# A change to a kernel

A Trainium2 kernel in raw Bass. Each change is traced through the code before it is run; then its result is given, and at the end why.

## The inputs

From the reference program:

~~~python
kernel_name = 'mk_macaron_d1_jaxref_r4_01ad4f'
~~~

The reference program's inputs, by name, type and shape:

~~~text
L0_attn_hidden_states: float32 [2, 2048, 256]
L0_attn_Wq: float32 [512, 256]
L0_attn_bq: float32 [512]
L0_attn_Wk: float32 [512, 256]
L0_attn_bk: float32 [512]
L0_attn_Wv: float32 [512, 256]
L0_attn_bv: float32 [512]
L0_attn_Wo: float32 [256, 512]
L0_attn_bo: float32 [256]
L0_ffn_w_gate: float32 [704, 256]
L0_ffn_w_up: float32 [704, 256]
L0_ffn_w_down: float32 [256, 704]
~~~

## The kernel

This version passes the check below. Parts that the changes do not touch are left out, as marked.

~~~python
from contextlib import ExitStack
import numpy as np
import concourse.bass as bass
from concourse import mybir
F32 = mybir.dt.float32
F32R = mybir.dt.float32r
ALU = mybir.AluOpType
ACT = mybir.ActivationFunctionType
AX_X = mybir.AxisListType.X
P = 128
BLOCK = 16
SIX = 6.0
# ... lines 13 to 18 left out
def macaron_kernel(nc, x_in, wq, bq, wk, bk, wv, bv, wo, bo, w_gate, w_up, w_down, out):
# ... lines 20 to 22 left out
    B = 2
    S = T // B
    NT = T // P
    NS = S // P
    KD = D // P
# ... lines 28 to 35 left out
    NG = S // 512
    QT = 4
    NQ = NT // QT
    HQ = NQ // B
    CH = NS
# ... lines 41 to 51 left out
    with ctx:
# ... lines 53 to 79 left out
        mhalf = sb("mhalf", [P, NT])
        r_all = sb("r_all", [P, NT])
        warm = sb("warm", [P, 1])
# ... lines 83 to 121 left out
        q_hi = sb("q_hi", [P, KD, QT * P], F32R, at=att)
        q_lo = sb("q_lo", [P, KD, QT * P], F32R, at=att)
        top = sb("top", [P, QT * P], at=att)
        plain = ExitStack()
        s_ring = sb("s_ring", [P, RING, QT * P], at=plain)
        plain.close()
        sb("slots_ahead_of_xk", [P, RING - 4, QT * P], at=plain)
        xk = sb("xk", [P, NS, D], at=plain)
        plain.close()
        sb("slots_ahead_of_xn", [P, RING - 2, QT * P], at=plain)
        xn = sb("xn", [P, 4, D], at=plain)
        plain.close()
        p_lo = sb("p_lo", [P, RING, QT * P], F32R, at=att)
        p_hi = sb("p_hi", [P, PR, QT * P], F32R, at=att)
        v_hl = sb("v_hl", [P, NS, VW], F32R, at=att)
        m2 = sb("m2", [P, QT], at=att)
        mr = sb("mr", [P, QT], at=att)
        shift = sb("shift", [P, QT], at=att)
        rinv = sb("rinv", [P, QT], at=att)
# ... lines 141 to 175 left out
        gu_done, silu_done, gu_read, xn_done = sem("gu_done"), sem("silu_done"), sem("gu_read"), sem("xn_done")
# ... lines 177 to 180 left out
        T_done, hi_done, sub_done, lo_done = sem("T_done"), sem("hi_done"), sem("sub_done"), sem("lo_done")
# ... lines 182 to 184 left out
        xk_done, xk2_done, kT_done, khi_done, klo_done = (sem("xk_done"), sem("xk2_done"), sem("kT_done"),
                                                          sem("khi_done"), sem("klo_done"))
        r_done, r_std, rb_done = sem("r_done"), sem("r_std"), sem("rb_done")
        v_done, vhi_done, vlo_done, ones_set = sem("v_done"), sem("vhi_done"), sem("vlo_done"), sem("ones_set")
        q_done, qhi_done, qlo_done, xb_done = sem("q_done"), sem("qhi_done"), sem("qlo_done"), sem("xb_done")
# ... lines 190 to 192 left out
        sh_done, spread_done, diff_done, exp_done = (sem("sh_done"), sem("spread_done"), sem("diff_done"),
# ... lines 194 to 214 left out
        def number_lo(f, k):
            return (NCH - 2) * f + k + LEAD + 1
# ... lines 217 to 232 left out
        def top_bank(n):
            return bank2[:, 1, :] if n == HQ - 1 else bank5[:, 1, :]
# ... lines 235 to 269 left out
        def down_groups(c):
            return {-1: (G1, G1 + 1), 0: (G1 + 2,)}.get(c, ())
# ... lines 272 to 307 left out
        def _(pool):
            nc.gpsimd.memset(ident[:], 0.0).then_inc(ident_set, 1)
            nc.gpsimd.memset(mhalf[:], -0.5).then_inc(half_set, 1)
# ... lines 311 to 314 left out
            def inverse_std(n):
                t = slice(QT * n, QT * (n + 1))
                pool.wait_ge(stats_done, NT + QT * (n + 1))
# ... lines 318 to 320 left out
                nc.gpsimd.tensor_tensor(out=rstd[:, t], in0=var[:, t], in1=mhalf[:, t],
# ... lines 322 to 326 left out
            def group_std(g):
# ... lines 328 to 335 left out
                nc.gpsimd.tensor_tensor(out=rstd[:, q], in0=var[:, q], in1=mhalf[:, q],
# ... lines 337 to 340 left out
            def output_std(g):
# ... lines 342 to 346 left out
                nc.gpsimd.tensor_tensor(out=rstd[:, q], in0=var[:, q], in1=mhalf[:, q],
# ... lines 348 to 413 left out
            first_ffn, second_ffn = ffn_step(0), ffn_step(1)
# ... lines 415 to 427 left out
            def p_lower(n, c):
                pool.wait_ge(phi_done, CH * n + c + 1)
                nc.gpsimd.tensor_tensor(out=lower_buf(n, c), in0=score_buf(n, c), in1=upper_buf(n, c).bitcast(F32),
                                        op=ALU.subtract).then_inc(plo_done, 1)
# ... lines 432 to 435 left out
                else:
                    pool.wait_ge(xk2_done, NS)
                nc.gpsimd.tensor_tensor(out=x[:, t, :], in0=x[:, t, :], in1=bias_row[:],
                                        op=ALU.add).then_inc(xb_done, 1)
            def keys_normalised(g):
                pool.wait_ge(o_nmr, NG + g + 1)
                if g:
                    pool.wait_ge(kT_done, NG + g)
                else:
                    pool.wait_ge(pv_done, CH * (HQ - 2) + 12)
                for a in range(4):
                    t = NS + 4 * g + a
                    nc.gpsimd.tensor_scalar(out=xn[:, a, :], in0=x[:, t, :], scalar1=nmean[:, t:t + 1],
                                            scalar2=rstd[:, t:t + 1], op0=ALU.add,
                                            op1=ALU.mult).then_inc(xk2_done, 1)
            for n in range(1, NQ):
                for c in range(CH):
                    p_lower(n - 1, c)
                    if n != HQ and c in (5, 7, 9, 11):
                        add_bias(QT * (n - 1) + (c - 5) // 2)
                    if n == HQ - 1 and c == 14:
                        keys_normalised(0)
                if n == HQ:
                    for a in range(QT):
                        add_bias(QT * (n - 1) + a)
                if n == 1:
                    output_std(NG * B - 1)
                if n == HQ - 1:
# ... lines 464 to 485 stand in the diff
            for c in range(8, 12):
                second_ffn(c, c % 2)
            inverse_std(NQ - 1)
            ffn_rounds(second_ffn, 12)
        @block.vector
        def _(dve):
            def tile_statistics(t):
                if t % 8 == 0:
                    dve.wait_ge(x_in_s[t // 8 + 1], 16)
                nc.vector.bn_stats(stats[:, t, :], x[:, t, :]).then_inc(stat_set, 1)
            def group_statistics(g):
                tiles = range(4 * g, 4 * g + 4)
                q = slice(tiles[0], tiles[-1] + 1)
                dve.wait_ge(stat_set, tiles[-1] - 7)
                for t in tiles:
                    nc.vector.bn_aggr(mv[:, t, :], stats[:, t, :]).then_inc(mv_done, 1)
                dve.wait_ge(mv_done, tiles[-1] - 7)
                nc.vector.tensor_scalar(out=nmean[:, q], in0=mv[:, q, 0], scalar1=-1.0, scalar2=None,
                                        op0=ALU.mult).then_inc(g_stats, 1)
                nc.vector.tensor_scalar(out=var[:, q], in0=mv[:, q, 1], scalar1=EPS, scalar2=None,
                                        op0=ALU.add).then_inc(g_stats, 1)
            nc.vector.memset(c_up[:], INV_SIX_UP).then_inc(sixths, 1)
            nc.vector.memset(c_neg[:], -1.0 / SIX).then_inc(sixths, 1)
            dve.wait_ge(sixths, 2)
            def weight_scales(n, first, last):
                c = slice(first * HB, last * HB)
                nc.vector.tensor_reduce(out=wsm[:, 0, c], in_=blocks(wraw[:, first * I:last * I]), axis=AX_X,
                                        op=ALU.max, apply_absolute_value=True).then_inc(wc["amax"], 1)
# ... lines 514 to 555 left out
            def ffn_step(f):
                def product(t):
                    dve.wait_ge(silu_done, NT * f + t + 1)
                    dve.wait_ge(gu_done, NT * f + t + 1)
                    nc.vector.tensor_tensor(out=z[:, 0:I], in0=gu[:, I:G], in1=silu[:],
                                            op=ALU.mult).then_inc(gu_read, 1)
                def scales(k, par):
# ... lines 563 to 566 left out
                    if lo == 0:
                        dve.wait_ge(gu_read, NT * f + k + 1)
# ... lines 569 to 669 left out
            second_ffn, second_blocks, second_product, scales, to_grid, scaled = ffn_step(1)
# ... lines 671 to 694 left out
            def keys_lower(b, g):
                dve.wait_ge(khi_done, b * NG + (g + 1))
                cols = slice(g * 512, (g + 1) * 512)
                nc.vector.tensor_tensor(out=k_lo[:, :, cols], in0=keys_bank(b, g), in1=k_hi[:, :, cols].bitcast(F32),
                                        op=ALU.subtract).then_inc(klo_done, 1)
            def queries_lower(n, e):
                dve.wait_ge(qhi_done, KD * n + e + 1)
                nc.vector.scalar_tensor_tensor(out=q_lo[:, e, :], in0=query_bank(n, e), scalar=bqk[:, e:e + 1],
                                               in1=q_hi[:, e, :].bitcast(F32), op0=ALU.add,
                                               op1=ALU.subtract).then_inc(qlo_done, 1)
# ... lines 705 to 709 left out
            def running_top(n, c):
                if c == 0:
                    return
                dve.wait_ge(evac_done, CH * n + c + 1)
                if c == 1:
                    if n:
                        dve.wait_ge(topT_done, n)
                    other = score_buf(n, 0)
                else:
                    dve.wait_ge(top_done, tops(n, c) - 1)
                    other = top[:]
                nc.vector.tensor_tensor(out=top[:], in0=score_bank(c), in1=other, op=ALU.max).then_inc(top_done, 1)
# ... lines 722 to 724 left out
            def shift_of(n):
                r = r_all[:, QT * n:QT * (n + 1)]
# ... lines 727 to 732 left out
            def shifted(n, c):
                dve.wait_ge(spread_done, n + 1)
                dve.wait_ge(evac_done, CH * n + c + 1)
                p = score_buf(n, c)
                nc.vector.tensor_tensor(out=p, in0=p, in1=shift_bank, op=ALU.subtract).then_inc(diff_done, 1)
            def inverse_sum(n, a):
                nc.vector.reciprocal(rinv[:, a:a + 1], out_banks[a][:, D:D + 1]).then_inc(ri_done, 1)
            def new_x(n, a):
                t = QT * n + a
# ... lines 742 to 744 left out
            def finish(n):
                dve.wait_ge(pv_done, CH * (n + 1))
                if n:
                    dve.wait_ge(x_att, QT * n)
                dve.wait_ge(xb_done, QT * (n + 1))
                inverse_sum(n, 0)
                for a in range(1, QT):
                    inverse_sum(n, a)
                    new_x(n, a - 1)
                new_x(n, QT - 1)
            def keys_normalised(g):
                dve.wait_ge(o_nmr, NG + g + 1)
                dve.wait_ge(kT_done, NG + g)
# ... lines 758 to 770 left out
            queries_lower(0, 1)
            values_lower(0, 0)
            values_lower(0, 1)
            keys_lower(0, 2)
            values_lower(0, 2)
            for t in range(4, 8):
                row_term(t)
            keys_lower(0, 3)
            running_top(0, 1)
            values_lower(0, 3)
            running_top(0, 2)
            running_top(0, 3)
            row_term(8)
            values_lower(0, 4)
            running_top(0, 4)
            running_top(0, 5)
            row_term(9)
            running_top(0, 6)
            values_lower(0, 5)
            for c in range(7, 13):
                running_top(0, c)
                row_term(3 + c)
            row_terms_whole(0)
            running_top(0, 13)
            running_top(0, 14)
            running_top(0, 15)
            for n in range(1, NQ):
                if n == HQ:
# ... lines 799 to 823 stand in the diff
                        values_lower(1, c - 11)
                        running_top(n, c)
                    values_lower(1, 5)
                    continue
                queries_lower(n, 0)
                maximum(n - 1)
                shift_of(n - 1)
                queries_lower(n, 1)
                if n % HQ == 1:
                    values_lower(n // HQ, 6)
                    values_lower(n // HQ, 7)
                shifted(n - 1, 0)
                shifted(n - 1, 1)
                if n >= 2 and n != HQ + 1:
                    finish(n - 2)
                for c in range(CH):
                    running_top(n, c)
                    if c + 2 < CH:
                        shifted(n - 1, c + 2)
                    if n in (1, 2) and c % 2:
                        row_term(NS * 3 // 2 - VH * (2 - n) + c // 2)
                if n == 2:
                    row_terms_whole(1)
            n = NQ - 1
# ... lines 848 to 867 stand in the diff
            ffn_rounds(second_ffn, 0)
        @block.scalar
        def _(act):
            act.wait_ge(ident_done, 1)
            nc.scalar.activation(neg_ident[:], ident[:], ACT.Copy, scale=-1.0).then_inc(neg_set, 1)
            def upper_group(n):
                _, hi_dst, lo_dst, _ = groups[n]
                act.wait_ge(wc["T"], n + 1)
                nc.scalar.activation(hi_dst, group_bank(n, hi_dst), ACT.Copy).then_inc(wc["hi"], 1)
            def lower_group(n):
                _, hi_dst, lo_dst, _ = groups[n]
                act.wait_ge(wc["sub"], n + 1)
                nc.scalar.activation(lo_dst, group_bank(n, hi_dst), ACT.Copy).then_inc(wc["lo"], 1)
            def weight_abs(i):
                act.wait_ge(wc["y"], i + 1)
                if i >= 2:
                    act.wait_ge(wc["grid"], i - 1 if i < 5 else i)
                nc.scalar.activation(wabs[i % 2 if i < 4 else 0], wy[:, i % 2, :], ACT.Abs,
                                     scale=ROUND).then_inc(wc["abs"], 1)
            def x_means(g):
                q = slice(4 * g, 4 * g + 4)
                act.wait_ge(x_in_s[g], 16)
                if g:
                    act.wait_ge(x_var, 4 * g)
                for t in range(4 * g, 4 * g + 4):
                    nc.scalar.activation(xjunk[:, t % 4, :], x[:, t, :], ACT.Identity,
                                         accum_out=total[:, t:t + 1]).then_inc(x_tot, 1)
                act.wait_ge(x_tot, 4 * (g + 1))
# ... lines 896 to 947 left out
            def keys_upper(b, g):
                act.wait_ge(kT_done, b * NG + (g + 1))
                if b:
                    act.wait_ge(s_done, CH * HQ)
                nc.scalar.activation(k_hi[:, :, g * 512:(g + 1) * 512], keys_bank(b, g),
                                     ACT.Copy).then_inc(khi_done, 1)
# ... lines 954 to 957 left out
            def new_statistics(t):
                act.wait_ge(x_att, t + 1)
                statistics(t, NT + t)
            def ffn_step(f):
                def absolute(k):
                    lo, hi = part(k)
                    if lo == 0:
                        act.wait_ge(y_done, NT * f + k + 1)
                    if hi == Z:
                        act.wait_ge(yx_done, NT * f + k + LEAD + 1)
                    if f or between(k, 1 - LEAD, NT - 1):
                        act.wait_ge(grid_done, number(f, k) - 1)
                    if f and at(k, 1):
                        act.wait_ge(x_att, NT)
                    nc.scalar.activation(yabs_of(f, k, lo, hi), y[:, lo:hi], ACT.Abs, scale=ROUND).then_inc(abs_done, 1)
# ... lines 973 to 979 left out
                def chain_upper(k, par):
                    bank = bank_of(k)
                    t = slice(0, HK + 1 + KD) if hidden(k) else slice(HK, HK + KD)
                    act.wait_ge(T_done, number(f, k))
                    nc.scalar.activation(T_hi[:, par, t, :], bank[:, t, :], ACT.Copy).then_inc(hi_done, 1)
                def chain_rest(k, par):
                    bank = bank_of(k)
                    t = slice(4 if f else 0, HK + KD) if hidden(k) else slice(HK, HK + KD)
                    act.wait_ge(sub_done, number_lo(f, k))
                    last = nc.scalar.activation(T_lo[:, par, t, :], bank[:, t, :], ACT.Copy)
                    if hidden(k):
                        last = nc.scalar.activation(T_hi[HR:P, par, HK + KD, :], bank[HR:P, HK + KD, :], ACT.Copy)
                    last.then_inc(lo_done, 1)
                def silu_gate(t):
                    act.wait_ge(gate_done, NT * f + t + 1)
                    if f or between(t, 1, NT - 1):
                        act.wait_ge(gu_read, NT * f + t)
                    nc.scalar.activation(silu[:], gu[:, 0:I], ACT.Silu).then_inc(silu_done, 1)
                def normalise(t):
                    if f:
                        act.wait_ge(nmr_done, t // QT + 1)
                    else:
                        act.wait_ge(g_nmr, t // 4 + 1)
                    if f or between(t, 1, NT - 1):
                        act.wait_ge(yx_done, NT * f + t)
                    nc.scalar.activation(z[:, I:Z], x[:, t, :], ACT.Identity, scale=rstd[:, bass.ds(t, 1)],
                                         bias=nmr[:, bass.ds(t, 1)]).then_inc(xn_done, 1)
                def step(c, par):
                    measured = f == 0 and 0 <= c - 2 < NT - 2
                    extra = f == 0
                    if chain(c + 1):
                        absolute(c + 1)
                    if late(c) and chain(c):
                        chain_upper(c, par)
                    if extra and c == NT - 1:
                        keys_upper(0, 0)
# ... lines 1016 to 1020 left out
                    if c < 0:
                        silu_gate(c + 3)
                    if extra and c == 0:
                        upper_group(G1 + 2)
                    if chain(c) and not late(c):
                        chain_upper(c, par)
# ... lines 1027 to 1032 left out
                    if c >= 0 and hidden(c + 3):
                        silu_gate(c + 3)
                    if chain(c) and not late(c):
                        chain_rest(c, par)
# ... lines 1037 to 1044 left out
                    if f and 2 <= c < 2 + 2 * QT:
                        new_statistics(NT - 2 * QT + c - 2)
                    if c + 7 < NT:
                        normalise(c + 7)
# ... lines 1049 to 1052 left out
                    if extra and c == NT - 1:
                        nc.scalar.activation(warm[:], mhalf[:, 0:1], ACT.Exp)
                        bias_rows()
                return step, normalise, absolute, chain_upper, chain_rest, silu_gate
            step, normalise, absolute, chain_upper, chain_rest, silu_gate = ffn_step(0)
# ... lines 1058 to 1063 left out
            normalise(0)
# ... lines 1065 to 1069 left out
            normalise(1)
            absolute(-4)
# ... lines 1072 to 1078 left out
            chain_upper(-4, 0)
            lower_group(4)
            lower_group(5)
            chain_rest(-4, 0)
            normalise(2)
            absolute(-3)
            weight_abs(4)
            x_means(1)
            normalise(3)
            x_variances(1)
            absolute(-2)
            silu_gate(0)
            chain_upper(-3, 1)
            query_bias()
            woT_out(0)
            chain_rest(-3, 1)
            woT_out(1)
            weight_abs(5)
            normalise(4)
            ffn_rounds(step, -2)
            step2, normalise, absolute, chain_upper, chain_rest, silu_gate = ffn_step(1)
            def queries_upper(n):
                if n:
                    act.wait_ge(s_done, CH * n)
                for e in range(KD):
                    act.wait_ge(q_done, KD * n + e + 1)
                    nc.scalar.activation(q_hi[:, e, :], query_bank(n, e), ACT.Identity, bias=bqk[:, e:e + 1],
                                         scale=1.0).then_inc(qhi_done, 1)
            def values_upper(b, h):
                act.wait_ge(v_done, VH * b + h + 1)
                if b:
                    act.wait_ge(pv_done, CH * HQ)
                nc.scalar.activation(v_hl[:, 2 * h:2 * h + 2, 0:D], value_bank(h), ACT.Copy).then_inc(vhi_done, 1)
            def evacuate(n, c):
                g = CH * n + c
                act.wait_ge(s_done, g + 1)
                if g >= RING:
                    act.wait_ge(pv_done, g - RING + 1)
                if n == HQ and c < 2:
                    act.wait_ge(kT_done, B * NG)
                nc.scalar.activation(score_buf(n, c), score_bank(c), ACT.Copy).then_inc(evac_done, 1)
            def exponential(n, c):
                act.wait_ge(diff_done, CH * n + c + 1)
                p = score_buf(n, c)
                nc.scalar.activation(p, p, ACT.Exp, scale=SCALE).then_inc(exp_done, 1)
            def p_upper(n, c):
                g = CH * n + c
                act.wait_ge(exp_done, g + 1)
                if g >= PR:
                    act.wait_ge(pv_done, g - PR + 1)
                else:
                    act.wait_ge(kT_done, NG)
                nc.scalar.activation(upper_buf(n, c), score_buf(n, c), ACT.Copy).then_inc(phi_done, 1)
            act.wait_ge(x_new, NT - 1)
            act.wait_ge(x_last, 1)
            act.wait_ge(aw["bias"], 1)
            keys_upper(0, 1)
            nc.scalar.activation(v_hl[:, :, D:D + 2], mhalf[:].rearrange("p (a b) -> p a b", b=2), ACT.Copy,
                                 scale=-2.0).then_inc(ones_set, 1)
            act.wait_ge(aw["bq_s"], 2)
            queries_upper(0)
            values_upper(0, 0)
            values_upper(0, 1)
            keys_upper(0, 2)
            values_upper(0, 2)
            evacuate(0, 0)
            keys_upper(0, 3)
            evacuate(0, 1)
            values_upper(0, 3)
            evacuate(0, 2)
            evacuate(0, 3)
            values_upper(0, 4)
            evacuate(0, 4)
            evacuate(0, 5)
            evacuate(0, 6)
            values_upper(0, 5)
            for c in range(7, CH):
                evacuate(0, c)
# ... lines 1157 to 1177 stand in the diff
                    values_upper(1, 5)
                    continue
                queries_upper(n)
                if n % HQ == 1:
# ... lines 1182 to 1238 stand in the diff
        def _(pe):
            def transpose(dst, src):
                return nc.tensor.transpose(dst, src, ident[:])
            def transpose_to(dst, src, first):
                return nc.tensor.matmul(dst, lhsT=src, rhs=ident[:], is_transpose=True, start=first, stop=True,
                                        skip_group_check=True)
            pe.wait_ge(ident_done, 1)
            def product(dst, left, right, first=True):
                for j in range(KE):
                    last = nc.tensor.matmul(dst, lhsT=left[:, j, :], rhs=right[:, j, :],
                                            start=first and j == 0, stop=j == KE - 1, skip_group_check=True)
                return last
            def key_query_product():
                pe.wait_ge(qk_in, 16 * 2)
                for dt in range(KD):
                    last = product(m_bank[:, dt * D:(dt + 1) * D], wq_s[:, :, dt * P:(dt + 1) * P], wk_s, dt == 0)
                last.then_inc(aw["m"], 1)
            def key_query_lower():
                pe.wait_ge(aw["m_hi"], 1)
                nc.tensor.matmul(m_bank, lhsT=neg_ident[:], rhs=m_hi[:].rearrange("p a d -> p (a d)"), start=False,
                                 stop=True, skip_group_check=True).then_inc(aw["m_sub"], 1)
            def query_bias():
                pe.wait_ge(aw["bcast"], 1)
                bq_col = b3[:, 0, :].unsqueeze(2)
                product(bq_sum[:, 0:1], bkB, bq_col)
                for e in range(KD):
                    last = product(bq_sum[:, 1 + e:2 + e], wk_s[:, :, e * P:(e + 1) * P], bq_col)
                last.then_inc(aw["bq"], 1)
# ... lines 1267 to 1293 left out
            def transpose_group(n):
# ... lines 1295 to 1299 left out
                elif n == G1:
                    pe.wait_ge(aw["nv_lo"], 1)
                elif n == G1 + 2:
# ... lines 1303 to 1310 left out
            def gate_up(par, part):
                lo, hi = ((0, 512), (512, 1024), (1024, G))[part]
                terms = [(T, kd, w) for kd in range(KD)
                         for T, w in ((T_hi, w1_hi), (T_hi, w1_lo), (T_lo, w1_hi))]
                for n, (T, kd, w) in enumerate(terms):
                    last = nc.tensor.matmul(gu[:, lo:hi], lhsT=T[:, par, HK + kd, :], rhs=w[:, kd, lo:hi],
                                            start=n == 0, stop=n == len(terms) - 1)
                if part == 1:
                    last.then_inc(gate_done, 1)
                if part == 2:
                    last.then_inc(gu_done, 1)
# ... lines 1322 to 1332 left out
            def transpose_chain(f, c):
                pe.wait_ge(zq_done, number(f, c))
                x_cols = [(HK + kd, Z + HR - D + kd * P) for kd in range(KD)]
                cols = x_cols
                if hidden(c):
                    cols = [(n, n * P) for n in range(HK)] + x_cols + [(HK + KD, HK * P)]
                for m, (n, col) in enumerate(cols):
                    last = transpose_to(T_bank(c)[:, n // 4, (n % 4) * P:(n % 4 + 1) * P],
                                        zq[:, col:col + P], m == 0 or n == 4)
                last.then_inc(T_done, 1)
            def chain_lower(f, c, par):
                pe.wait_ge(hi_done, number(f, c))
                if hidden(c):
                    for bank in range(1 if f else 0, 2):
                        last = nc.tensor.matmul(bank2[:, bank, :], lhsT=neg_ident[:],
                                                rhs=T_hi[:, par, 4 * bank:4 * bank + 4, :],
                                                start=False, stop=True, skip_group_check=True)
                else:
                    last = nc.tensor.matmul(bank2[:, 1, P:3 * P], lhsT=neg_ident[:],
                                            rhs=T_hi[:, par, HK:HK + KD, :],
                                            start=False, stop=True, skip_group_check=True)
                last.then_inc(sub_done, 1)
            def ffn_step(f):
                def step(c, par):
                    gated = c + 3 < NT
                    extra = f == 0
                    pe.wait_ge(lo_done, number_lo(f, c) - 1)
                    if extra and c == -1:
                        value_output_lower()
                    if gated:
                        pe.wait_ge(gu_read, NT * f + c + 3)
                        gate_up(1 - par, 0)
                    if gated and c < 0:
                        gate_up(1 - par, 1)
                        gate_up(1 - par, 2)
# ... lines 1368 to 1381 left out
                    if gated and c >= 0:
                        gate_up(1 - par, 1)
                    if extra and c == NT - 3:
                        pe.wait_ge(gu_read, NT)
                        key_bias_row()
                    chain_lower(f, c, par)
# ... lines 1388 to 1393 left out
                    if gated and c >= 0:
                        gate_up(1 - par, 2)
                    if hidden(c):
# ... lines 1397 to 1401 left out
                        pe.wait_ge(lo_done, number_lo(f, c))
# ... lines 1403 to 1405 left out
                def last_two():
                    pe.wait_ge(gu_read, NT * (f + 1))
# ... lines 1408 to 1422 left out
            def transpose_keys(b, g):
                if b:
                    pe.wait_ge(xk2_done, 4 * (g + 1))
                else:
                    pe.wait_ge(xk_done, 4 * (g + 1))
                to = keys_bank(b, g)
                for kd in range(KD):
                    for a in range(4):
                        last = transpose(to[:, kd, a * P:(a + 1) * P], keys_input(b, g, a)[:, kd * P:(kd + 1) * P])
                last.then_inc(kT_done, 1)
# ... lines 1433 to 1452 left out
            chain_lower(0, -4, 0)
            pe.wait_ge(wc["lo"], G1)
            pe.wait_ge(aw["m_lo"], 1)
            pe.wait_ge(lo_done, number_lo(0, -4))
            for columns in range(3):
                gate_up(0, columns)
# ... lines 1459 to 1461 left out
            chain_lower(0, -3, 1)
# ... lines 1463 to 1465 left out
            def queries(n):
                b, g = n // HQ, n % HQ
                pe.wait_ge(klo_done, b * NG + g + 1)
                if n == 0:
                    pe.wait_ge(x_last, 1)
                elif n == HQ:
                    pe.wait_ge(m_done, HQ)
                else:
                    pe.wait_ge(top_done, tops(n - 1, CH - 2))
                cols = slice(g * QT * P, (g + 1) * QT * P)
# ... lines 1476 to 1482 left out
            def values(b, h):
                pe.wait_ge(klo_done, b * NG + h // 2 + 1)
                if h >= 2:
                    pe.wait_ge(vlo_done, VH * b + h - 1)
                elif b:
                    pe.wait_ge(x_att, NS)
                elif h:
# ... lines 1490 to 1499 left out
            def scores(n, c):
                pe.wait_ge(qlo_done, KD * (n + 1))
                pe.wait_ge(klo_done, NG + NG if n >= HQ else c // 4 + 1)
                if c == 1 and n and n != HQ:
                    pe.wait_ge(m_done, n)
                if c >= 2:
                    pe.wait_ge(evac_done, CH * n + c - 1)
                if c >= 3:
                    pe.wait_ge(top_done, tops(n, c - 2))
                t = slice(c * P, (c + 1) * P)
                terms = [(kk, q, kd) for kd in range(KD)
                         for kk, q in ((k_hi, q_hi), (k_hi, q_lo), (k_lo, q_hi))]
                for i, (kk, q, kd) in enumerate(terms):
                    last = nc.tensor.matmul(score_bank(c), lhsT=kk[:, kd, t], rhs=q[:, kd, :],
                                            start=i == 0, stop=i == len(terms) - 1)
                last.then_inc(s_done, 1)
            def transpose_top(n):
                pe.wait_ge(top_done, tops(n, CH - 1))
                for a in range(QT):
                    last = transpose_to(top_bank(n)[:, a * P:(a + 1) * P], top[:, a * P:(a + 1) * P], a == 0)
                last.then_inc(topT_done, 1)
            def spread_shift(n):
                pe.wait_ge(sh_done, n + 1)
                if n:
                    pe.wait_ge(diff_done, CH * n)
                else:
                    pe.wait_ge(klo_done, NG)
                for a in range(QT):
                    last = transpose_to(shift_bank[:, a * P:(a + 1) * P],
                                        shift[:, a:a + 1].to_broadcast([P, P]), a == 0)
                last.then_inc(spread_done, 1)
            def weighted_values(n, c):
                g = CH * n + c
                pe.wait_ge(plo_done, g + 1)
                if c == 0 and n % HQ == 0:
                    pe.wait_ge(vlo_done, VH * (n // HQ + 1))
                    if n == 0:
                        pe.wait_ge(ones_set, 1)
                for a in range(QT):
                    if c == 0 and n:
                        pe.wait_ge(x_att, QT * (n - 1) + a + 1)
                    q = slice(a * P, (a + 1) * P)
                    o = out_banks[a]
                    hi, lo = upper_buf(n, c), lower_buf(n, c)
                    nc.tensor.matmul(o[:, 0:D + 2], lhsT=hi[:, q], rhs=v_hl[:, c, 0:D + 2],
                                     start=c == 0, stop=False, skip_group_check=True)
                    nc.tensor.matmul(o[:, 0:D], lhsT=hi[:, q], rhs=v_hl[:, c, D + 2:],
                                     start=False, stop=False, skip_group_check=True)
                    last = nc.tensor.matmul(o[:, 0:D + 2], lhsT=lo[:, q], rhs=v_hl[:, c, 0:D + 2],
                                            start=False, stop=c == CH - 1, skip_group_check=True)
                last.then_inc(pv_done, 1)
            queries(0)
            values(0, 0)
            values(0, 1)
            pe.wait_ge(aw["rows_s"], 2)
            transpose_keys(0, 2)
            values(0, 2)
            scores(0, 0)
            pe.wait_ge(klo_done, 2)
            transpose_keys(0, 3)
            scores(0, 1)
            values(0, 3)
            scores(0, 2)
            scores(0, 3)
            values(0, 4)
            scores(0, 4)
            scores(0, 5)
            scores(0, 6)
            values(0, 5)
            for c in range(7, CH):
                scores(0, c)
            queries(1)
            transpose_top(0)
            values(0, 6)
            spread_shift(0)
            values(0, 7)
# ... lines 1576 to 1590 stand in the diff
                        values(1, c - 11)
                        scores(n, c)
                    values(1, 5)
                    queries(n + 1)
                    transpose_top(n)
                    values(1, 6)
# ... lines 1597 to 1603 stand in the diff
                        weighted_values(n - 2, CH - 1)
# ... lines 1605 to 1615 stand in the diff
                    queries(n + 1)
                    transpose_top(n)
                    weighted_values(n - 1, CH - 3)
                    spread_shift(n)
                    weighted_values(n - 1, CH - 2)
            n = NQ - 1
# ... lines 1622 to 1664 stand in the diff
        'L0_attn_bv', 'L0_attn_Wo', 'L0_attn_bo', 'L0_ffn_w_gate', 'L0_ffn_w_up', 'L0_ffn_w_down']
def kernel(**inputs):
    import concourse.bacc as _bacc
    from concourse.bass_utils import run_bass_kernel_spmd as _run
    nc = _bacc.Bacc("TRN2", target_bir_lowering=False, num_devices=1)
    arrays, args = {}, []
    for name in _INS:
        a = np.ascontiguousarray(inputs[name])
        if a.ndim == 3:
            a = a.reshape(-1, a.shape[-1])
        arrays[f"in_{name}"] = a
        args.append(nc.dram_tensor(f"in_{name}", a.shape, mybir.dt.from_np(a.dtype), kind="ExternalInput").ap())
    out = nc.dram_tensor("out_0", arrays[f"in_{_INS[0]}"].shape, F32, kind="ExternalOutput").ap()
    macaron_kernel(nc, *args, out)
    r = _run(nc, [arrays], core_ids=[0])
    return r.results[0]["out_0"].reshape(np.shape(inputs[_INS[0]]))
~~~

## The check

Each version is built for the chip and then run in the instruction-level simulator with its race detector on. The run must end, and the outputs must be finite and agree with the reference within bounds. A version can fail by a data race, a semaphore race, a deadlock, NaN or inf, wrong values, a read of memory that it has not written, or a refusal by the build. The simulator fills memory that was never written with NaN and refuses most reads of bytes that still belong to an earlier tile. The race detector takes semaphore waits and drains, with what follows from them, as order. Queue order serves between TensorE's matmuls and transposes, except in the row-tile case below; on another engine it does not order a compute instruction's write after an earlier compute instruction's read, whatever the distance. It also counts as data races, when nothing orders them, two engines on one PSUM bank and 32-partition quadrant, reads included; two matmuls from different row tiles of one tiling mode into one bank and quadrant; and two Pool instructions in which different Q7 cores both read or both write the same 16 partitions, the cores being counted from each operand's start partition. A wait on an engine's compute instruction covers its earlier compute instructions. Most reads of SBUF or PSUM bytes last written under another tensor's name are refused, padding included.

## Change 1, to the kernel above

~~~diff
--- before.py
+++ after.py
@@ -464,22 +464,22 @@
                     keys_normalised(1)
                 if n >= 3:
                     inverse_std(n - 3)
+            p_lower(NQ - 1, 0)
             second_ffn(-5, 1)
-            p_lower(NQ - 1, 0)
-            p_lower(NQ - 1, 1)
+            for c in range(1, 10):
+                p_lower(NQ - 1, c)
             second_ffn(-4, 0)
-            for c in range(2, 7):
-                p_lower(NQ - 1, c)
             inverse_std(NQ - 3)
-            for c in range(7, 11):
-                p_lower(NQ - 1, c)
+            p_lower(NQ - 1, 10)
+            p_lower(NQ - 1, 11)
+            second_ffn(-3, 1)
+            p_lower(NQ - 1, 12)
+            second_ffn(-2, 0)
+            p_lower(NQ - 1, 13)
             for a in range(QT):
                 add_bias(QT * (NQ - 1) + a)
-            second_ffn(-3, 1)
-            p_lower(NQ - 1, 11)
-            second_ffn(-2, 0)
-            for c in range(12, CH):
-                p_lower(NQ - 1, c)
+            p_lower(NQ - 1, 14)
+            p_lower(NQ - 1, 15)
             for c in range(-1, 8):
                 second_ffn(c, c % 2)
             inverse_std(NQ - 2)
@@ -799,25 +799,31 @@
                     maximum(n - 1)
                     shift_of(n - 1)
                     keys_lower(1, 0)
-                    shifted(n - 1, 0)
+                    for c in range(3):
+                        shifted(n - 1, c)
                     finish(n - 2)
                     queries_lower(n, 0)
                     queries_lower(n, 1)
-                    shifted(n - 1, 1)
-                    shifted(n - 1, 2)
+                    shifted(n - 1, 3)
+                    shifted(n - 1, 4)
                     keys_normalised(2)
                     keys_lower(1, 1)
-                    shifted(n - 1, 3)
-                    shifted(n - 1, 4)
+                    shifted(n - 1, 5)
+                    shifted(n - 1, 6)
+                    shifted(n - 1, 7)
                     keys_normalised(3)
                     keys_lower(1, 2)
-                    shifted(n - 1, 5)
-                    shifted(n - 1, 6)
+                    shifted(n - 1, 8)
+                    shifted(n - 1, 9)
+                    shifted(n - 1, 10)
                     keys_lower(1, 3)
-                    for c in range(7, CH):
-                        shifted(n - 1, c)
-                        running_top(n, c - 7)
+                    shifted(n - 1, 11)
+                    for c in range(8):
+                        running_top(n, c)
+                        if c + 12 < CH:
+                            shifted(n - 1, c + 12)
                     finish(n - 1)
+                    running_top(n, 8)
                     running_top(n, 9)
                     running_top(n, 10)
                     for c in range(11, CH):
@@ -848,20 +854,20 @@
             maximum(n)
             shift_of(n)
             scales(-4, 0)
+            shifted(n, 0)
             scaled(-4)
-            shifted(n, 0)
+            shifted(n, 1)
             to_grid(-4)
-            shifted(n, 1)
+            shifted(n, 2)
+            shifted(n, 3)
+            finish(n - 1)
+            for c in range(4, CH):
+                shifted(n, c)
             scales(-3, 1)
             scaled(-3)
-            finish(n - 1)
-            for c in range(2, 5):
-                shifted(n, c)
             second_blocks(-4, 0)
-            for c in range(5, CH):
-                shifted(n, c)
+            second_product(0)
             second_blocks(-3, 1)
-            second_product(0)
             second_ffn(-2, 0)
             second_ffn(-1, 1)
             finish(n)
@@ -1157,21 +1163,31 @@
             for n in range(1, NQ):
                 if n == HQ:
                     keys_upper(1, 0)
-                    for c in range(7):
+                    for c in range(4):
                         exponential(n - 1, c)
                         p_upper(n - 1, c)
-                        if c == 0:
-                            queries_upper(n)
-                        if c in (1, 3, 5):
-                            keys_upper(1, (c + 1) // 2)
-                    for c in range(7, CH):
+                    queries_upper(n)
+                    exponential(n - 1, 4)
+                    keys_upper(1, 1)
+                    p_upper(n - 1, 4)
+                    exponential(n - 1, 5)
+                    p_upper(n - 1, 5)
+                    exponential(n - 1, 6)
+                    p_upper(n - 1, 6)
+                    keys_upper(1, 2)
+                    for c in range(7, 10):
                         exponential(n - 1, c)
                         p_upper(n - 1, c)
-                        evacuate(n, c - 7)
-                        if c >= 11 and c - 11 < QT:
-                            new_statistics(QT * (n - 2) + c - 11)
-                    evacuate(n, 9)
-                    evacuate(n, 10)
+                    keys_upper(1, 3)
+                    for c in range(8):
+                        if c + 10 < CH:
+                            exponential(n - 1, c + 10)
+                            p_upper(n - 1, c + 10)
+                        evacuate(n, c)
+                    for c in range(8, 11):
+                        evacuate(n, c)
+                        new_statistics(QT * (n - 2) + c - 8)
+                    new_statistics(QT * (n - 2) + 3)
                     for c in range(11, CH):
                         values_upper(1, c - 11)
                         evacuate(n, c)
@@ -1182,57 +1198,78 @@
                     values_upper(n // HQ, 6)
                     values_upper(n // HQ, 7)
                 for c in range(CH):
-                    exponential(n - 1, c)
-                    p_upper(n - 1, c)
-                    evacuate(n, c)
+                    if n == NQ - 1:
+                        if c == 0:
+                            exponential(n - 1, 0)
+                        if c >= 4:
+                            exponential(n - 1, c - 2)
+                            p_upper(n - 1, c - 2)
+                        evacuate(n, c)
+                        if c == 1:
+                            p_upper(n - 1, 0)
+                        if c == 2:
+                            exponential(n - 1, 1)
+                        if c == 3:
+                            p_upper(n - 1, 1)
+                    elif n % HQ == 1 and c < 3:
+                        evacuate(n, c)
+                        exponential(n - 1, c)
+                        p_upper(n - 1, c)
+                    else:
+                        exponential(n - 1, c)
+                        p_upper(n - 1, c)
+                        evacuate(n, c)
                     if n == 1 and c in (4, 7):
                         statistics(NT - 2 + (c - 4) // 3, NT - 2 + (c - 4) // 3)
                     if n >= 2 and c in (4, 7, 10, 13):
                         new_statistics(QT * (n - 2) + (c - 4) // 3)
             n = NQ - 1
             normalise(0)
+            for c in (CH - 2, CH - 1):
+                exponential(n - 1, c)
+                p_upper(n - 1, c)
+            exponential(n, 0)
+            p_upper(n, 0)
             absolute(-4)
             normalise(1)
-            for c in range(2):
+            exponential(n, 1)
+            p_upper(n, 1)
+            exponential(n, 2)
+            chain_upper(-4, 0)
+            p_upper(n, 2)
+            exponential(n, 3)
+            p_upper(n, 3)
+            exponential(n, 4)
+            chain_rest(-4, 0)
+            for c in range(4, 10):
+                p_upper(n, c)
+                exponential(n, c + 1)
+            for c in range(11, CH):
                 exponential(n, c)
-                p_upper(n, c)
-            chain_upper(-4, 0)
             absolute(-3)
             normalise(2)
-            for c in range(2, 4):
-                exponential(n, c)
-                p_upper(n, c)
-            chain_rest(-4, 0)
-            exponential(n, 4)
+            nc.scalar.activation(warm[:], mhalf[:, 0:1], ACT.Silu)
+            silu_gate(0)
+            chain_upper(-3, 1)
             absolute(-2)
             normalise(3)
-            chain_upper(-3, 1)
-            p_upper(n, 4)
-            exponential(n, 5)
-            p_upper(n, 5)
+            p_upper(n, 10)
             chain_rest(-3, 1)
-            for c in range(6, 11):
-                exponential(n, c)
-                p_upper(n, c)
-            for c in range(11, CH):
-                exponential(n, c)
-            nc.scalar.activation(warm[:], mhalf[:, 0:1], ACT.Silu)
-            silu_gate(0)
             p_upper(n, 11)
             absolute(-1)
+            normalise(4)
+            silu_gate(1)
             chain_upper(-2, 0)
             p_upper(n, 12)
             chain_rest(-2, 0)
-            normalise(4)
+            absolute(0)
             normalise(5)
-            silu_gate(1)
             p_upper(n, 13)
-            absolute(0)
+            silu_gate(2)
             chain_upper(-1, 1)
             p_upper(n, 14)
             chain_rest(-1, 1)
             p_upper(n, 15)
-            silu_gate(2)
             normalise(6)
             ffn_rounds(step2, 0)
         @block.tensor
@@ -1576,15 +1613,16 @@
             lag = 2
             for n in range(1, NQ):
                 if n == HQ:
-                    for c in range(7):
-                        weighted_values(n - 1, c)
-                        if c in (0, 2, 4):
-                            pe.wait_ge(klo_done, NG + c // 2 + 1)
-                            pe.wait_ge(qlo_done, KD * (n + 1))
-                            transpose_keys(1, c // 2 + 1)
-                    for c in range(9):
+                    for g, last_c in ((1, 3), (2, 6), (3, 8)):
+                        pe.wait_ge(klo_done, NG + g)
+                        pe.wait_ge(qlo_done, KD * (n + 1))
+                        transpose_keys(1, g)
+                        for c in range({1: 0, 2: 3, 3: 6}[g], last_c):
+                            weighted_values(n - 1, c)
+                    for c in range(8):
                         scores(n, c)
-                        weighted_values(n - 1, c + 7)
+                        weighted_values(n - 1, c + 8)
+                    scores(n, 8)
                     scores(n, 9)
                     scores(n, 10)
                     for c in range(11, CH):
@@ -1597,7 +1635,7 @@
                     spread_shift(n)
                     values(1, 7)
                     continue
-                lag = 4 if n == NQ - 1 else 2
+                lag = {HQ - 1: 3, NQ - 1: 4}.get(n, 2)
                 for c in range(CH):
                     scores(n, c)
                     if c == 0 and n % HQ != 1:
@@ -1605,11 +1643,12 @@
                     if lag <= c < CH - 1:
                         weighted_values(n - 1, c - lag)
                 if n == HQ - 1:
-                    weighted_values(n - 1, CH - 3)
+                    weighted_values(n - 1, CH - 4)
                     transpose_top(n)
                     transpose_keys(1, 0)
+                    weighted_values(n - 1, CH - 3)
+                    spread_shift(n)
                     weighted_values(n - 1, CH - 2)
-                    spread_shift(n)
                     weighted_values(n - 1, CH - 1)
                     queries(n + 1)
                 elif n + 1 < NQ:
@@ -1622,43 +1661,40 @@
             weighted_values(n - 1, CH - 5)
             transpose_top(n)
             weighted_values(n - 1, CH - 4)
+            spread_shift(n)
             weighted_values(n - 1, CH - 3)
-            spread_shift(n)
             weighted_values(n - 1, CH - 2)
+            weighted_values(n - 1, CH - 1)
             transpose_chain(1, -4)
-            weighted_values(n - 1, CH - 1)
+            weighted_values(n, 0)
             chain_lower(1, -4, 0)
-            weighted_values(n, 0)
-            weighted_values(n, 1)
+            for c in range(1, 6):
+                weighted_values(n, c)
             pe.wait_ge(lo_done, number_lo(1, -4))
+            gate_up(0, 0)
+            gate_up(0, 1)
+            pe.wait_ge(diff_done, CH * NQ)
+            gate_up(0, 2)
             transpose_chain(1, -3)
-            weighted_values(n, 2)
-            weighted_values(n, 3)
+            weighted_values(n, 6)
             chain_lower(1, -3, 1)
-            for c in range(4, 7):
-                weighted_values(n, c)
-            pe.wait_ge(diff_done, CH * NQ)
+            weighted_values(n, 7)
+            pe.wait_ge(lo_done, number_lo(1, -3))
+            pe.wait_ge(gu_read, NT + 1)
             for columns in range(3):
-                gate_up(0, columns)
-            pe.wait_ge(lo_done, number_lo(1, -3))
+                gate_up(1, columns)
             transpose_chain(1, -2)
-            weighted_values(n, 7)
             weighted_values(n, 8)
             chain_lower(1, -2, 0)
             weighted_values(n, 9)
-            pe.wait_ge(gu_read, NT + 1)
-            for columns in range(3):
-                gate_up(1, columns)
             pe.wait_ge(lo_done, number_lo(1, -2))
-            transpose_chain(1, -1)
-            weighted_values(n, 10)
-            weighted_values(n, 11)
-            chain_lower(1, -1, 1)
-            weighted_values(n, 12)
             pe.wait_ge(gu_read, NT + 2)
             for columns in range(3):
                 gate_up(0, columns)
-            for c in range(13, CH):
+            transpose_chain(1, -1)
+            weighted_values(n, 10)
+            chain_lower(1, -1, 1)
+            for c in range(11, CH):
                 weighted_values(n, c)
             rounds(1, 0)
 _INS = ['L0_attn_hidden_states', 'L0_attn_Wq', 'L0_attn_bq', 'L0_attn_Wk', 'L0_attn_bk', 'L0_attn_Wv',
~~~

### Trace

Step 1. The hunks, in order.
- Pool tail: `p_lower(NQ - 1, c)`, `second_ffn(-5..-2)`, `inverse_std(NQ - 3)` and `add_bias` are reordered. Semaphores phi_done, plo_done, xb_done.
- DVE at n == HQ: `shifted`, `finish`, `queries_lower`, `keys_normalised`, `keys_lower` and `running_top` are reordered. Semaphores diff_done, qlo_done, klo_done, top_done, x_att.
- DVE tail: `shifted(n, c)` moves ahead of `scales(-3, 1)`, and `second_product(0)` goes before `second_blocks(-3, 1)`.
- ACT at n == HQ: `exponential`, `p_upper`, `queries_upper`, `keys_upper`, `evacuate` and `new_statistics` are reordered. Semaphores exp_done, phi_done, qhi_done, khi_done, evac_done.
- ACT at n == NQ-1 and n % HQ == 1: `evacuate` now runs ahead of `exponential`. The ACT tail is reordered.
- PE at n == HQ: `transpose_keys(1, g)` comes before its group of `weighted_values`. At n == HQ-1 the lag is 3.
- PE tail: `spread_shift` is earlier, gate_up(0,0) and gate_up(0,1) precede the diff_done wait, and chain and weighted steps are re-interleaved.

Step 2. Sizes. Pool's `c == 14` and DVE's `c in range(11, CH)` fit CH = NS = 16, and `NG = S // 512` with S = 16*128 = 2048 gives NG = 4. B = 2 gives NT = 32, NQ = 8, HQ = 4. `keys_bank` is used with `[:, kd, ...]` and `KD = D // P`. KD's number is not printed, but `queries_lower(n, 0)` and `queries_lower(n, 1)` show KD = 2.

Step 3. Pool tail: does p_lower(7,0) before `second_ffn(-5, 1)` block? It waits phi_done 113, from ACT's `exponential(n, 0)` and `p_upper(n, 0)`, which now stand before `absolute(-4)`. The exponential needs diff_done 113, and DVE issues `shifted(n, 0)` before `scaled(-4)`. That closes in the printed lines. The body of Pool's `second_ffn` is left out.

Step 4. DVE at n == HQ = 4, with n-1 = 3. On entry diff_done can reach 48, since the n = 3 pass finished `shifted(2, 0..15)`. The new order is:
- maximum(3), shift_of(3), keys_lower(1,0)
- `for c in range(3): shifted(n - 1, c)`: diff_done 49, 50, 51
- finish(2)
- queries_lower(4,0), queries_lower(4,1)
- shifted(3,3): diff_done 52
- shifted(3,4): diff_done 53

What does queries_lower wait on? `dve.wait_ge(qhi_done, KD * n + e + 1)`: for n = 4, e = 0 that is 2*4 + 0 + 1 = 9. Four earlier query blocks (n = 0..3) give 8 increments, so the ninth must come from ACT's `queries_upper(4)`.

Step 5. Where does ACT issue `queries_upper(4)`? In the new code:
- keys_upper(1,0)
- `for c in range(4): exponential(n - 1, c); p_upper(n - 1, c)`
- `queries_upper(n)`

The exponential waits `act.wait_ge(diff_done, CH * n + c + 1)` with n = 3: c = 0 waits 49, c = 1 waits 50, c = 2 waits 51, c = 3 waits 16*3 + 3 + 1 = 52. So ACT must see diff_done 52 before it reaches queries_upper(4).

Step 6. Could 52 come from elsewhere? diff_done is incremented in the printed `shifted` alone, `.then_inc(diff_done, 1)`, once per call. The fourth call of block 3 is `shifted(n - 1, 3)`, behind both queries_lower calls on the DVE queue. The Trainium skill gives each engine one instruction stream, with ScalarE and VectorE queues strictly FIFO, so neither engine can pass its blocked wait.

Could qhi_done reach 9 otherwise? It is incremented in `queries_upper`, once per e, and the ACT program calls that for n = 0, then once per loop pass: in the n == HQ branch (which ends in `continue`) and in the common branch for the others. Before n = 4 it has been called for 0, 1, 2, 3, giving 8. Nothing printed gives a ninth.

So DVE waits for qhi_done 9, behind which stands diff_done 52, and ACT waits for diff_done 52, behind which stands qhi_done 9. The cycle closes.

Step 7. Was the removed code free of it? Old ACT called `queries_upper(n)` right after c == 0, which needed diff_done 49 only, and old DVE had `shifted(n - 1, 0)` before queries_lower. The cycle is therefore new: three shifted calls ahead on DVE against four exponentials ahead on ACT.

Step 8. Does something fail before this point? Up to n = 3 the changes are small.
- n = 1, ACT: evacuate(1,c) first for c < 3. scores(1,2) needs evac_done 17, given by evacuate(1,0). exponential(0,2) needs the third shifted, issued after running_top(1,0), which returns at once for c = 0. It runs on.
- n = 3, PE: lag 3 issues weighted_values(2, 0..11), then 12, `transpose_top`, `transpose_keys(1, 0)`, 13, `spread_shift`, 14, 15, so all sixteen occur once.
- `transpose_keys(1, 0)` waits xk2_done 4, from Pool after p_lower(2,14). That call's `pv_done` wait is 16*2 + 12 = 44, and weighted_values(2,11) gives it. p_lower(2,14) follows p_upper(2,14), which ACT issues during its n = 3 loop.
- `spread_shift(3)` needs diff_done 48 and sh_done 4, both available before the cycle.

PE then runs queries(4), which needs klo_done 5 (keys_lower(1,0), issued before finish(2)) and m_done 4. q_done can therefore rise, but ACT never reaches the code that waits on it.

Step 9. The remaining places, briefly. At n = 7, evacuate(7,1) precedes p_upper(6,0), and PE's weighted_values(6,0) at c = 4 finds it, so that loop moves. In the PE tail, gate_up(0,0) and gate_up(0,1) run before `pe.wait_ge(diff_done, CH * NQ)`. That is safe only if shift_bank lies outside gu's first two banks, and the placement line is left out. Both are past the cycle and are not reached.

Step 10. Weighing. The ACT/DVE cycle at n == HQ rests on printed lines, depends on no timing, and precedes everything in the tail. The forecast is that the run stops with ACT at `exponential(3, 3)` and DVE at `queries_lower(4, 0)`, each waiting for the other. A race in the earlier passes is possible but nothing printed points to one.

Verdict before the run: it deadlocks (chance of passing: 2 in 100).

### Result

The version deadlocked.

~~~text
DeadlockException: Deadlock detected!
simulate(): machine quiescent with 20 timeline(s) still parked — deadlock:
  core 0 I-10381: parked on SemWait { wait: SyncWait { sync_type: semaphore, id: 201, ant_name: Some("qlo_done"), wait_mode: sem_ge_imm, wait_value: Some(10), wait_reg: None }, receive_overhead_ns: 12 }
  core 0 I-2721: parked on SemWait { wait: SyncWait { sync_type: semaphore, id: 200, ant_name: Some("qhi_done"), wait_mode: sem_ge_imm, wait_value: Some(9), wait_reg: None }, receive_overhead_ns: 7 }
  core 0 I-5658: parked on SemWait { wait: SyncWait { sync_type: semaphore, id: 211, ant_name: Some("diff_done"), wait_mode: sem_ge_imm, wait_value: Some(52), wait_reg: None }, receive_overhead_ns: 8 }
  core 0 I-682: parked on SemWait { wait: SyncWait { sync_type: semaphore, id: 213, ant_name: Some("phi_done"), wait_mode: sem_ge_imm, wait_value: Some(52), wait_reg: None }, receive_overhead_ns: 35 }
[cut]
~~~

## Trying a fix

Steps 4 to 6 found it: I-2721 is DVE's queries_lower(4, 0) on qhi_done 9, I-5658 is ACT's exponential(3, 3) on diff_done 52. The qlo_done 10 (PE) and phi_done 52 (Pool) waits only follow. Three exponentials may precede queries_upper, so the fourth moves behind it.

~~~diff
--- before.py
+++ after.py
@@ -1164,8 +1164,10 @@
                 if n == HQ:
                     keys_upper(1, 0)
-                    for c in range(4):
+                    for c in range(3):
                         exponential(n - 1, c)
                         p_upper(n - 1, c)
                     queries_upper(n)
+                    exponential(n - 1, 3)
+                    p_upper(n - 1, 3)
                     exponential(n - 1, 4)
                     keys_upper(1, 1)
~~~

Before queries_upper(4) ACT now needs only diff_done 51, which DVE supplies before queries_lower. Then qhi_done reaches 10, DVE issues shifted(3, 3), and PE passes qlo_done 10. Every call still occurs once, with no space added. The later key blocks close in the printed order. The main risk is a fault hidden until now in the tail, where the bank of shift_bank, PR and the bodies of second_ffn are left out. Chance of passing: 80 in 100.

The patched version passed the check.

The run confirms that the cycle closed between ACT and DVE and that no second fault stood behind it in the simulator; the patched version was not run on a chip. The patch cures the fault and adds no wait. It gives up one part of the change: the fourth `exponential` and `p_upper` ahead of `queries_upper(4)`. Moving `shifted(3, 3)` ahead of `queries_lower(4, 0)` on DVE would open this cycle too, and keep that part only if `PR` is at least 4: `p_upper(3, 3)` waits for pv_done 52 - PR, and PE gives no more than 48 before it waits for qlo_done 10. The value of `PR` is left out.

## Why change 1 failed

The wait values and the program order decide the case: ahead of `queries_lower`, DVE must issue every `shifted` call that ACT's exponentials ahead of `queries_upper` wait for. Before the change ACT ran one exponential there, and `shifted(n - 1, 0)` covered it. The Trainium skill's overview of the architecture gives each engine its own instruction stream, and its PSUM page calls the ScalarE and VectorE queues strict FIFO. A chip would hang too; not run.

The trace in hindsight. The forecast was right, by the right cause. Steps 4 to 6 decided it, and both of their wait values hold.

One slip outside the argument: step 1's "`evacuate` now runs ahead of `exponential`" does not hold at `n == NQ-1`, c = 0, where `exponential(n - 1, 0)` comes first, and at `n % HQ == 1` it holds only for c < 3.

Step 3 left `second_ffn` open, and its "closes in the printed lines" passes over `scales(-4, 0)`, which stands ahead of `shifted(n, 0)` and whose body is partly left out. Step 9 rested on left-out lines too: RING and PR behind the waits on pv_done, and the placement of shift_bank against gu. The first run stopped before both places. The patched version keeps them as the change wrote them, the early `gate_up(0, 0)` and `gate_up(0, 1)` included, and passed the simulator; that says nothing about the chip.

To carry over. When work is moved on two in-order engines that feed each other, write the semaphore value each needs before its next hand-over: the count of `shifted` calls ahead of `queries_lower` must cover the `exponential` calls ahead of `queries_upper`.
